# Softplus of the step size rebuilt as a clamped logarithm plus a short series, with the Pool residual subtractions of the B split widened to all partitions

A Trainium2 kernel in raw Bass, reviewed for correctness before it was run.

## The reference

~~~python
import numpy as np
import jax
import jax.numpy as jnp
def _softmax(x, axis=-1):
    return jax.nn.softmax(x, axis=axis)
def _gelu(x):
    return jax.nn.gelu(x, approximate=True)
def _silu(x):
    return jax.nn.silu(x)
def _sigmoid(x):
    return jax.nn.sigmoid(x)
def _layernorm(x, axis=-1, eps=1e-05):
    m = jnp.mean(x, axis=axis, keepdims=True)
    v = jnp.var(x, axis=axis, keepdims=True)
    return (x - m) / jnp.sqrt(v + eps)
def _scatter_add(tgt, idx, src, axis=0):
    return tgt.at[idx].add(src)
def _segment_sum(src, seg, n):
    return jax.ops.segment_sum(src, seg, n)
kernel_name = 'mk_adaln_d1_jaxref_r8_e0be88'
def setup_inputs(seed: int=0):
    np.random.seed(seed)
    _w = jnp.asarray
    def _L0_attn_setup():
        import jax, jax.numpy as jnp
        import numpy as np
        D_MODEL = 128
        D_INNER = 2 * D_MODEL
        D_STATE = 16
        D_CONV = 4
        DT_RANK = D_MODEL // 16
        B, L = (2, 128)
        def _causal_depthwise_conv(u, conv_w, conv_b):
            K = conv_w.shape[-1]
            u = jnp.pad(u, ((0, 0), (0, 0), (K - 1, 0)))
            y = jax.lax.conv_general_dilated(u, conv_w, window_strides=(1,), padding='VALID', dimension_numbers=('NCH', 'OIH', 'NCH'), feature_group_count=u.shape[1])
            return y + conv_b[None, :, None]
        def _selective_scan(u, delta, A, Bm, Cm, D_skip):
            dA = jnp.exp(jnp.einsum('ble,en->blen', delta, A))
            dBu = jnp.einsum('ble,bln,ble->blen', delta, Bm, u)
            def step(h, inp):
                dA_t, dBu_t, C_t = inp
                h = dA_t * h + dBu_t
                y_t = jnp.einsum('ben,bn->be', h, C_t)
                return (h, y_t)
            h0 = jnp.zeros((u.shape[0], A.shape[0], A.shape[1]), dtype=u.dtype)
            xs = (jnp.swapaxes(dA, 0, 1), jnp.swapaxes(dBu, 0, 1), jnp.swapaxes(Cm, 0, 1))
            _, ys = jax.lax.scan(step, h0, xs)
            y = jnp.swapaxes(ys, 0, 1)
            return y + u * D_skip[None, None, :]
        key = jax.random.key(seed)
        ks = jax.random.split(key, 12)
        s = lambda fan_in: 1.0 / np.sqrt(fan_in)
        x = jax.random.normal(ks[0], (B, L, D_MODEL), dtype=jnp.float32)
        W_in = jax.random.normal(ks[1], (D_MODEL, 2 * D_INNER), dtype=jnp.float32) * s(D_MODEL)
        conv_w = jax.random.normal(ks[2], (D_INNER, 1, D_CONV), dtype=jnp.float32) * s(D_CONV)
        conv_b = jax.random.normal(ks[3], (D_INNER,), dtype=jnp.float32) * 0.02
        W_xp = jax.random.normal(ks[4], (D_INNER, DT_RANK + 2 * D_STATE), dtype=jnp.float32) * s(D_INNER)
        W_dt = jax.random.normal(ks[5], (DT_RANK, D_INNER), dtype=jnp.float32) * s(DT_RANK)
        dt = jnp.exp(jax.random.uniform(ks[6], (D_INNER,)) * (np.log(0.1) - np.log(0.001)) + np.log(0.001))
        dt_bias = dt + jnp.log(-jnp.expm1(-dt))
        A_log = jnp.log(jnp.broadcast_to(jnp.arange(1, D_STATE + 1, dtype=jnp.float32), (D_INNER, D_STATE)))
        D_skip = jnp.ones((D_INNER,), dtype=jnp.float32)
        W_out = jax.random.normal(ks[7], (D_INNER, D_MODEL), dtype=jnp.float32) * s(D_INNER)
        return {'x': x, 'W_in': W_in, 'conv_w': conv_w, 'conv_b': conv_b, 'W_xp': W_xp, 'W_dt': W_dt, 'dt_bias': dt_bias, 'A_log': A_log, 'D_skip': D_skip, 'W_out': W_out}
    _L0_attn_in = _L0_attn_setup()
    def _L0_ffn_setup():
        import jax, jax.numpy as jnp
        import numpy as np
        D_MODEL = 128
        DEPTH = 8
        M = 2 ** DEPTH
        N_INTERNAL = M - 1
        B, T = (8, 512)
        def _leaf_probs(gate):
            BT = gate.shape[0]
            lp = jnp.ones((BT, M), dtype=gate.dtype)
            for level in range(DEPTH):
                n = 2 ** level
                half = M // (2 * n)
                g = gate[:, n - 1:2 * n - 1]
                f = jnp.stack([1.0 - g, g], axis=-1)
                f = jnp.broadcast_to(f[..., None], (BT, n, 2, half))
                lp = lp * f.reshape(BT, M)
            return lp
        key = jax.random.key(seed)
        ks = jax.random.split(key, 7)
        x = jax.random.normal(ks[0], (B, T, D_MODEL), dtype=jnp.float32)
        Wq = jax.random.normal(ks[1], (D_MODEL, D_MODEL), dtype=jnp.float32) * 0.02
        routers = jax.random.normal(ks[2], (N_INTERNAL, D_MODEL), dtype=jnp.float32) * 0.02
        leaf_keys = jax.random.normal(ks[3], (M, D_MODEL), dtype=jnp.float32) * 0.02
        leaf_values = jax.random.normal(ks[4], (M, D_MODEL), dtype=jnp.float32) * 0.02
        Wout_w = jax.random.normal(ks[5], (D_MODEL, D_MODEL), dtype=jnp.float32) * 0.02
        Wout_b = jax.random.normal(ks[6], (D_MODEL,), dtype=jnp.float32) * 0.02
        return {'x': x, 'Wq': Wq, 'routers': routers, 'leaf_keys': leaf_keys, 'leaf_values': leaf_values, 'Wout_w': Wout_w, 'Wout_b': Wout_b}
    _L0_ffn_in = _L0_ffn_setup()
    _L0_c = _w((lambda *s: np.random.randn(*s).astype(np.float32) * 0.05)(2, 128))
    _L0_wmod = _w((lambda *s: np.random.randn(*s).astype(np.float32) * 0.05)(128, 6 * 128) * 128 ** (-0.5))
    _d = {'L0_attn_x': _L0_attn_in['x'], 'L0_attn_W_in': _L0_attn_in['W_in'], 'L0_attn_conv_w': _L0_attn_in['conv_w'], 'L0_attn_conv_b': _L0_attn_in['conv_b'], 'L0_attn_W_xp': _L0_attn_in['W_xp'], 'L0_attn_W_dt': _L0_attn_in['W_dt'], 'L0_attn_dt_bias': _L0_attn_in['dt_bias'], 'L0_attn_A_log': _L0_attn_in['A_log'], 'L0_attn_D_skip': _L0_attn_in['D_skip'], 'L0_attn_W_out': _L0_attn_in['W_out'], 'L0_ffn_Wq': _L0_ffn_in['Wq'], 'L0_ffn_routers': _L0_ffn_in['routers'], 'L0_ffn_leaf_keys': _L0_ffn_in['leaf_keys'], 'L0_ffn_leaf_values': _L0_ffn_in['leaf_values'], 'L0_ffn_Wout_w': _L0_ffn_in['Wout_w'], 'L0_ffn_Wout_b': _L0_ffn_in['Wout_b'], 'L0_c': _L0_c, 'L0_wmod': _L0_wmod}
    _x0 = _d['L0_attn_x']
    _d['L0_attn_x'] = jax.random.normal(jax.random.fold_in(jax.random.key(seed), 1), (2, 2048, 128), dtype=_x0.dtype)
    del _x0
    return _d
def reference(L0_attn_x, L0_attn_W_in, L0_attn_conv_w, L0_attn_conv_b, L0_attn_W_xp, L0_attn_W_dt, L0_attn_dt_bias, L0_attn_A_log, L0_attn_D_skip, L0_attn_W_out, L0_ffn_Wq, L0_ffn_routers, L0_ffn_leaf_keys, L0_ffn_leaf_values, L0_ffn_Wout_w, L0_ffn_Wout_b, L0_c, L0_wmod):
    def _L0_attn_ref(x, W_in, conv_w, conv_b, W_xp, W_dt, dt_bias, A_log, D_skip, W_out):
        import jax, jax.numpy as jnp
        import numpy as np
        D_MODEL = 128
        D_INNER = 2 * D_MODEL
        D_STATE = 16
        D_CONV = 4
        DT_RANK = D_MODEL // 16
        B, L = (2, 128)
        def _causal_depthwise_conv(u, conv_w, conv_b):
            K = conv_w.shape[-1]
            u = jnp.pad(u, ((0, 0), (0, 0), (K - 1, 0)))
            y = jax.lax.conv_general_dilated(u, conv_w, window_strides=(1,), padding='VALID', dimension_numbers=('NCH', 'OIH', 'NCH'), feature_group_count=u.shape[1])
            return y + conv_b[None, :, None]
        def _selective_scan(u, delta, A, Bm, Cm, D_skip):
            dA = jnp.exp(jnp.einsum('ble,en->blen', delta, A))
            dBu = jnp.einsum('ble,bln,ble->blen', delta, Bm, u)
            def step(h, inp):
                dA_t, dBu_t, C_t = inp
                h = dA_t * h + dBu_t
                y_t = jnp.einsum('ben,bn->be', h, C_t)
                return (h, y_t)
            h0 = jnp.zeros((u.shape[0], A.shape[0], A.shape[1]), dtype=u.dtype)
            xs = (jnp.swapaxes(dA, 0, 1), jnp.swapaxes(dBu, 0, 1), jnp.swapaxes(Cm, 0, 1))
            _, ys = jax.lax.scan(step, h0, xs)
            y = jnp.swapaxes(ys, 0, 1)
            return y + u * D_skip[None, None, :]
        xz = x @ W_in
        xp, z = jnp.split(xz, 2, axis=-1)
        u = _causal_depthwise_conv(jnp.swapaxes(xp, 1, 2), conv_w, conv_b)
        u = jax.nn.silu(jnp.swapaxes(u, 1, 2))
        x_dbl = u @ W_xp
        dt_r, Bm, Cm = jnp.split(x_dbl, [DT_RANK, DT_RANK + D_STATE], axis=-1)
        delta = jax.nn.softplus(dt_r @ W_dt + dt_bias)
        A = -jnp.exp(A_log)
        y = _selective_scan(u, delta, A, Bm, Cm, D_skip)
        y = y * jax.nn.silu(z)
        return y @ W_out
    def _L0_ffn_ref(x, Wq, routers, leaf_keys, leaf_values, Wout_w, Wout_b):
        import jax, jax.numpy as jnp
        import numpy as np
        D_MODEL = 128
        DEPTH = 8
        M = 2 ** DEPTH
        N_INTERNAL = M - 1
        B, T = (8, 512)
        def _leaf_probs(gate):
            BT = gate.shape[0]
            lp = jnp.ones((BT, M), dtype=gate.dtype)
            for level in range(DEPTH):
                n = 2 ** level
                half = M // (2 * n)
                g = gate[:, n - 1:2 * n - 1]
                f = jnp.stack([1.0 - g, g], axis=-1)
                f = jnp.broadcast_to(f[..., None], (BT, n, 2, half))
                lp = lp * f.reshape(BT, M)
            return lp
        Bv, Tv, d = x.shape
        q = jnp.einsum('btd,ed->bte', x, Wq)
        q_flat = q.reshape(Bv * Tv, d)
        gate = jax.nn.sigmoid(q_flat @ routers.T)
        leaf_prob = _leaf_probs(gate)
        ret = (leaf_prob @ leaf_values).reshape(Bv, Tv, d)
        return jnp.einsum('btd,ed->bte', ret, Wout_w) + Wout_b
    x = L0_attn_x
    mod = (_silu(L0_c) @ L0_wmod).reshape(L0_c.shape[0], 6, 1, -1)
    sa, ca, ga, sb, cb, gb = (mod[:, 0], mod[:, 1], mod[:, 2], mod[:, 3], mod[:, 4], mod[:, 5])
    ga = (2 * (ga >= 0) - 1) * jnp.maximum(jnp.abs(ga), 0.25)
    gb = (2 * (gb >= 0) - 1) * jnp.maximum(jnp.abs(gb), 0.25)
    h = _layernorm(x, axis=-1) * (1 + ca) + sa
    x = x + ga * _L0_attn_ref(h, L0_attn_W_in, L0_attn_conv_w, L0_attn_conv_b, L0_attn_W_xp, L0_attn_W_dt, L0_attn_dt_bias, L0_attn_A_log, L0_attn_D_skip, L0_attn_W_out)
    h = _layernorm(x, axis=-1) * (1 + cb) + sb
    x = x + gb * _L0_ffn_ref(h, L0_ffn_Wq, L0_ffn_routers, L0_ffn_leaf_keys, L0_ffn_leaf_values, L0_ffn_Wout_w, L0_ffn_Wout_b)
    return x
_drawn_inputs = setup_inputs
def setup_inputs(seed=0):
    import zlib
    import numpy as np
    out = dict(_drawn_inputs(seed))
    spreads = {'L0_attn_D_skip': (1.0, 0.6)}
    factors = {'L0_attn_conv_b': 8.0,
     'L0_attn_W_xp': 3.651,
     'L0_attn_W_dt': 7.571,
     'L0_attn_dt_bias': 6.864,
     'L0_attn_A_log': 7.46,
     'L0_ffn_Wq': 64.0,
     'L0_ffn_routers': 64.0,
     'L0_ffn_leaf_values': 64.0,
     'L0_ffn_Wout_w': 64.0,
     'L0_ffn_Wout_b': 64.0}
    for name, (base, spread) in spreads.items():
        noise = np.random.default_rng([zlib.crc32(name.encode()), seed]).standard_normal(out[name].shape)
        drawn = base * np.exp(spread * noise) if base else spread * noise
        out[name] = jnp.asarray(drawn.astype(out[name].dtype))
    for name, factor in factors.items():
        out[name] = (out[name] * factor).astype(out[name].dtype)
    return out
~~~

## The kernel before

This version failed with a data race:

~~~text
RaceCondition: Serialization hazard (Pool instruction with Q7 core 0 reading SBUF partitions 96-111 then Pool instruction with Q7 core 6 reading SBUF partitions 96-111): the earlier instruction is Pool instruction #21 and engine Pool is only synchronized with Pool instructions through #20 when the current instruction issues; two Q7 cores both reading, or both writing, the same 16 SBUF partitions at the same time can corrupt data and hang the Pool engine (seen on trn2 hardware). Make the Pool engine wait for the earlier instruction's completion before it issues the current one.
Earlier instruction:
I-223 :  PL TensorTensor wait:S[b_mid_ready]>=1 out=[dt.float32@b_rest_set+49152:[[512, 32], [1, 512]]] in=[dt.float32@b_rest_set+49152:[[512, 32], [1, 512]], dt.bfloat16@b_parts_set+98304:[[1024, 32], [1, 512]]] op=AluOpType.subtract  update:S[b_rest2_ready]++1
Current instruction:
I-226 :  PL TensorTensor wait:S[silu_done]>=1 out=[dt.float32@du_set:[[2048, 128], [1, 512]]] in=[dt.float32@delta_set:[[2048, 128], [1, 512]], dt.float32@zu_set+1024:[[4096, 128], [1, 512]]] op=AluOpType.mult  update:S[du_ready]++1
~~~

Parts that the change does not touch are left out, as marked.

~~~python
import concourse.bass as bass
from concourse import mybir
from contextlib import ExitStack
def kernel_body(
    nc: bass.Bass,
    x: bass.AP,
    W_in: bass.AP,
    conv_w: bass.AP,
    conv_b: bass.AP,
    W_xp: bass.AP,
    W_dt: bass.AP,
    dt_bias: bass.AP,
    A_log: bass.AP,
    D_skip: bass.AP,
    W_out: bass.AP,
    Wq: bass.AP,
    routers: bass.AP,
    leaf_values: bass.AP,
    Wo: bass.AP,
    Wo_b: bass.AP,
    c: bass.AP,
    wmod: bass.AP,
    out: bass.AP,
):
    f32 = mybir.dt.float32
    bf16 = mybir.dt.bfloat16
    ALU = mybir.AluOpType
    ACT = mybir.ActivationFunctionType
    P = 128
    BATCH, L, DM = x.shape
    DI = W_out.shape[0]
    HALVES = DI // P
    R = W_dt.shape[0]
    N = (W_xp.shape[1] - R) // 2
    TAPS = conv_w.shape[2]
    HALO = TAPS - 1
    T = 512
    TILES = T // P
    CHUNKS = L // T
    GROUPS = BATCH * CHUNKS
    STEPS = N * HALVES
    K = GROUPS * STEPS
    NODES = routers.shape[0]
    LEAVES = leaf_values.shape[0]
    DEPTH = LEAVES.bit_length() - 1
    EPS = 1e-5
    GATE_MIN = 0.25
    QUARTERS = 4
    NQ = N // QUARTERS
    B_HI, C_ROW, DT_ROW, B_MID, B_LO = 0, N, 2 * N, 64, 96
    ONE_ROW = DT_ROW + R
    RB, RY, RD, RH, RM = 3, 3, 4, 4, 2
    AHEAD_EXP, AHEAD_FILL, AHEAD_DBU, LAG_SUM = 3, 2, 1, 3
    F_STATS, F_XHAT, F_TR, F_XP, F_CONV, F_Z = 0, 2, 3, (5, 6), (8, 10), (9, 10)
    F_SILU, F_XD, F_HI, F_R1, F_MID, F_R2, F_LO = 15, 17, 18, 19, 20, 21, 22
    F_DT, F_SP, F_DELTA, F_DU = (19, 20), (20, 21), (22, 24), (23, 25)
    T_GATE, T_OUT, T_ADD, T_STATS, T_XHAT, T_TR = (4, 5), 7, 8, 9, 10, 12
    T_NODE, T_TANH, T_SIG, T_LEAF, T_PT, T_FF, T_FIN = (13, 14), 15, 16, (18, 20, 22, 24), (27, 28), 30, 31
    JOBS = [("f", "tr", 0, F_TR), ("f", "xp", 0, F_XP[0]), ("f", "xp", 1, F_XP[1]), ("t", "out", 0, T_OUT),
            ("f", "z", 0, F_Z[0]), ("f", "z", 1, F_Z[1]), ("t", "tr", 0, T_TR), ("t", "node", 0, T_NODE[0]),
            ("t", "node", 1, T_NODE[1]), ("f", "xd", 0, F_XD), ("f", "dt", 0, F_DT[0]), ("f", "dt", 1, F_DT[1]),
            ("t", "pt", 0, T_PT[0]), ("t", "pt", 1, T_PT[1]), ("t", "ff", 0, T_FF)]
    BY_DVE = {"out", "dt", "ff"}
    job_at, freed_at, freed = {}, [], {"act": 0, "dve": 0}
    for g in range(-1, GROUPS + 1):
        for side, name, part, _ in JOBS:
            own = g + 1 if side == "f" else g - 1
            if 0 <= own < GROUPS:
                job_at[side, name, part, own] = len(freed_at)
                by = "dve" if name in BY_DVE else "act"
                freed[by] += 1
                freed_at.append((by, freed[by]))
    ctx = ExitStack()
    with ctx:
        def sb(name, shape, dt=f32):
            return ctx.enter_context(nc.sbuf_tensor(name, shape, dt))
        def sem(name):
            return ctx.enter_context(nc.semaphore(name))
        ident = sb("ident", [P, P])
        sel = sb("sel", [P, N, P], bf16)
        ones = sb("ones", [P, P])
        half_col = sb("half_col", [P, 1])
        one_at = sb("one_at", [P, 1])
        w_in = sb("w_in", [P, 2 * DI])
        w_xp = sb("w_xp", [P, HALVES, P])
        w_dt = sb("w_dt", [P, DI])
        w_out = sb("w_out", [P, HALVES, DM])
        wq = sb("wq", [P, DM])
        rout = sb("rout", [P, 2, DM])
        leafv = sb("leafv", [P, 2, DM])
        wo = sb("wo", [P, DM])
        wo_b = sb("wo_b", [1, DM])
        taps = sb("taps", [P, HALVES, TAPS])
        cbias = sb("cbias", [P, HALVES])
        dskip = sb("dskip", [P, HALVES])
        alog = sb("alog", [P, HALVES, N])
        a_neg = sb("a_neg", [P, HALVES, N])
        c_col = sb("c_col", [P, BATCH])
# ... lines 99 to 120 left out
        zu = sb("zu", [P, 2, 2 * HALVES, T])
        delta = sb("delta", [P, 2, HALVES, T])
        du = sb("du", [P, 2, HALVES, T])
        b_parts = sb("b_parts", [P, 2, T], bf16)
        f_bn = sb("f_bn", [P, TILES, 6])
        f_mv = sb("f_mv", [P, TILES, 2])
        f_ve = sb("f_ve", [P, TILES])
        f_rs = sb("f_rs", [P, TILES])
        f_xhat = sb("f_xhat", [P, TILES, DM])
        f_hT = sb("f_hT", [P, T])
        xpad = sb("xpad", [P, HALVES, HALO + T])
        xd = sb("xd", [P, T])
        b_rest = sb("b_rest", [P, T])
        sp_abs = sb("sp_abs", [P, HALVES, T])
        sp_e = sb("sp_e", [P, HALVES, T])
        sp_w = sb("sp_w", [P, HALVES, T])
        sp_ln = sb("sp_ln", [P, HALVES, T])
        yg = sb("yg", [P, HALVES, T])
        t_bn = sb("t_bn", [P, TILES, 6])
        t_mv = sb("t_mv", [P, TILES, 2])
        t_ve = sb("t_ve", [P, TILES])
        t_rs = sb("t_rs", [P, TILES])
        t_xhat = sb("t_xhat", [P, TILES, DM])
        t_hT = sb("t_hT", [P, T])
        th = sb("th", [P, TILES, LEAVES])
        go_r = sb("go_r", [P, TILES, LEAVES])
        go_l = sb("go_l", [P, TILES, LEAVES])
        prob = [sb(f"prob{i}", [P, TILES, LEAVES]) for i in range(2)]
        probT = sb("probT", [P, 2, T])
        bb = [ctx.enter_context(nc.psum_tensor(f"bb{i}", [P, T], f32)) for i in range(RB)]
        yb = [ctx.enter_context(nc.psum_tensor(f"yb{i}", [P, T], f32)) for i in range(RY)]
        mb = [ctx.enter_context(nc.psum_tensor(f"mb{i}", [P, T], f32)) for i in range(RM)]
        c_dram = nc.dram_tensor("c_dram", [GROUPS, N, T], f32, kind="Internal").ap()
# ... lines 154 to 175 left out
        s_job = sem("job_done")
        s_free = {"act": sem("job_read_by_act"), "dve": sem("job_read_by_dve")}
        s_fvar = sem("f_var_ready")
        s_frs = sem("f_rstd_ready")
        s_fxh = sem("f_xhat_ready")
        s_fhT = sem("f_hT_ready")
        s_xpad = sem("xp_copied")
        s_conv = sem("conv_done")
        s_silu = sem("silu_done")
        s_xd = sem("xd_ready")
        s_hi = sem("b_hi_ready")
        s_r1 = sem("b_rest1_ready")
        s_mid = sem("b_mid_ready")
        s_r2 = sem("b_rest2_ready")
        s_lo = sem("b_parts_ready")
        s_sp = sem("softplus_parts_ready")
        s_delta = sem("delta_ready")
        s_du = sem("du_ready")
        s_cst = sem("c_stored")
        s_cld = [sem(f"c_loaded{q}") for q in range(QUARTERS)]
        s_gate = sem("y_gated")
        s_add = sem("mamba_added")
        s_tvar = sem("t_var_ready")
        s_trs = sem("t_rstd_ready")
        s_txh = sem("t_xhat_ready")
        s_thT = sem("t_hT_ready")
        s_sig = sem("node_sigmoids_ready")
        s_prob = sem("leaf_probs_ready")
        s_pT = sem("probT_ready")
        s_fin = sem("out_ready")
        s_out = sem("out_stored")
        block = ctx.enter_context(nc.Block())
        def job(side, name, part, g):
            n = job_at[side, name, part, g]
            return n, mb[n % RM]
        def wait_job(eng, n):
            eng.wait_ge(s_job, n + 1)
        def wait_bank(eng, n):
            if n >= RM:
                by, count = freed_at[n - RM]
                eng.wait_ge(s_free[by], count)
        def saves(k):
            g, s = divmod(k, STEPS)
            per_batch = (CHUNKS - 1) * STEPS
            return (g // CHUNKS) * per_batch + (g % CHUNKS) * STEPS + (s if g % CHUNKS < CHUNKS - 1 else 0)
        n_weights = 0
        @block.sync
        def _(sp):
# ... lines 224 to 248 left out
            xp_v = W_xp.rearrange("(h p) j -> p h j", p=P)
            for row, first, count in ((B_HI, R, N), (C_ROW, R + N, N), (DT_ROW, 0, R), (B_MID, R, N), (B_LO, R, N)):
                load(w_xp[:, :, row:row + count], xp_v[:, :, first:first + count])
            sp.wait_ge(s_rt, 1)
# ... lines 253 to 256 left out
            for g in range(-1, GROUPS + 1):
                f, t = g + 1, g - 1
                if f < GROUPS:
                    sp.wait_ge(s_xd, f + 1)
                    sp.dma_start(c_dram[f, :, :], xd[C_ROW:C_ROW + N, :]).then_inc(s_cst, 16)
                    sp.wait_ge(s_cst, 16 * (f + 1))
                    for q in range(QUARTERS):
# ... lines 264 to 273 left out
            sp.wait_ge(s_out, 16 * GROUPS)
        @block.gpsimd
        def _(pool):
            seq = 0
            def chain(ins):
                nonlocal seq
                seq += 1
                ins.then_inc(s_pool, 1)
                pool.wait_ge(s_pool, seq)
            nc.gpsimd.memset(w_xp[:, :, :], 0.0).then_inc(s_wz, 1)
            nc.gpsimd.memset(rout[:, 1, :], 0.0).then_inc(s_rt, 1)
            chain(nc.gpsimd.memset(ident[:, :], 0.0))
            chain(nc.gpsimd.affine_select(out=ident[:, :], in_=ident[:, :], compare_op=ALU.not_equal, fill=1.0,
                                          base=0, pattern=[[-1, P]], channel_multiplier=1))
            chain(nc.gpsimd.memset(one_at[:, :], 0.0))
            chain(nc.gpsimd.affine_select(out=one_at[:, :], in_=one_at[:, :], compare_op=ALU.not_equal, fill=1.0,
                                          base=-ONE_ROW, pattern=[[0, 1]], channel_multiplier=1))
            nc.gpsimd.memset(half_col[:, :], 0.5)
            chain(nc.gpsimd.memset(ones[:, :], 1.0))
            nc.gpsimd.memset(xpad[:, :, 0:HALO], 0.0).then_inc(s_const, 1)
            chain(nc.gpsimd.memset(sel[:, :, :], 0.0))
            for first in (B_HI, B_MID, B_LO):
                chain(nc.gpsimd.affine_select(out=sel[:, :, :], in_=sel[:, :, :], compare_op=ALU.not_equal,
                                              fill=1.0, base=-first, pattern=[[-1, N], [0, P]],
                                              channel_multiplier=1))
            nc.gpsimd.memset(half_col[:, :], 0.5).then_inc(s_const, 1)
            def leaf_level(level):
                n = 1 << level
                dst = prob[level % 2][:, :, 0:2 * n].rearrange("p i (n two) -> p i n two", two=2)
                src = prob[(level + 1) % 2][:, :, 0:n]
                for side, go in ((0, go_l), (1, go_r)):
                    node = go[:, :, n - 1:2 * n - 1]
                    if level == 0:
                        last = nc.gpsimd.tensor_copy(dst[:, :, :, side], node)
                    else:
                        last = nc.gpsimd.tensor_tensor(dst[:, :, :, side], src, node, ALU.mult)
                    if side == 0:
                        last.then_inc(s_pool, 1)
                return last
            for g in range(-1, GROUPS + 1):
                f, t = g + 1, g - 1
                front, tail = f < GROUPS, t >= 0
                for s in range(STEPS):
                    if 0 <= g < GROUPS:
                        k, n = g * STEPS + s, s // HALVES
                        q = n // NQ
                        if s % (NQ * HALVES) == 0:
                            pool.wait_ge(s_cld[q], 16 * (g + 1))
                        pool.wait_ge(s_scan, k + 1)
                        if k >= RH:
                            pool.wait_ge(s_sum, k - RH + 1)
                        nc.gpsimd.tensor_tensor(hc[:, k % RH, :], h[:, k % RH, :], c_rows[:, q, n % NQ, :],
                                                ALU.mult).then_inc(s_hc, 1)
                    if front and s == F_R1:
                        pool.wait_ge(s_hi, f + 1)
                        nc.gpsimd.tensor_tensor(b_rest[B_MID:P, :], xd[B_MID:P, :], b_parts[B_MID:P, f % 2, :],
                                                ALU.subtract).then_inc(s_r1, 1)
                    if front and s == F_R2:
                        pool.wait_ge(s_r1, f + 1)
                        pool.wait_ge(s_mid, f + 1)
                        nc.gpsimd.tensor_tensor(b_rest[B_LO:P, :], b_rest[B_LO:P, :], b_parts[B_LO:P, f % 2, :],
                                                ALU.subtract).then_inc(s_r2, 1)
                    if front and s in F_DU:
                        half = F_DU.index(s)
                        pool.wait_ge(s_delta, HALVES * f + half + 1)
                        pool.wait_ge(s_silu, f + 1)
                        nc.gpsimd.tensor_tensor(du[:, f % 2, half, :], delta[:, f % 2, half, :],
                                                zu[:, f % 2, HALVES + half, :], ALU.mult).then_inc(s_du, 1)
                    if tail and s in T_LEAF:
                        if s == T_LEAF[0]:
                            pool.wait_ge(s_sig, t + 1)
                            levels = range(0, DEPTH - 3)
                        else:
                            levels = [DEPTH - 4 + T_LEAF.index(s)]
                        for level in levels:
                            if level:
                                pool.wait_ge(s_pool, seq)
                            if level == DEPTH - 1 and t >= 1:
                                wait_job(pool, job("t", "pt", 1, t - 1)[0])
                            last = leaf_level(level)
                            seq += 1
                            if level == DEPTH - 1:
                                last.then_inc(s_prob, 1)
                            else:
                                seq += 1
                                last.then_inc(s_pool, 1)
        @block.scalar
        def _(act):
            seq = 0
            def chain(ins):
                nonlocal seq
                seq += 1
                ins.then_inc(s_aseq, 1)
                act.wait_ge(s_aseq, seq)
            def rstd(var, out_, done, done_sem):
                act.wait_ge(var, done)
                chain(nc.scalar.activation(out_[0][:, :], out_[1][:, :], ACT.Ln))
                nc.scalar.activation(out_[0][:, :], out_[0][:, :], ACT.Exp, scale=-0.5).then_inc(done_sem, 1)
            act.wait_ge(s_w, 16 * n_weights)
            act.wait_ge(s_const, 2)
            nc.scalar.activation(c_silu[:, :], c_col[:, :], ACT.Silu).then_inc(s_csilu, 1)
            nc.scalar.preload_act_table_set("natural_log_exp_and_others")
            nc.scalar.activation(a_neg[:, :, :], alog[:, :, :], ACT.Exp).then_inc(s_aexp, 1)
            for g in range(-1, GROUPS + 1):
                f, t = g + 1, g - 1
                front, tail = f < GROUPS, t >= 0
                fb, tb = f // CHUNKS, t // CHUNKS
                for s in range(STEPS):
                    k = g * STEPS + s
                    ke = k + AHEAD_EXP
                    if 0 <= ke < K:
                        ge, se = divmod(ke, STEPS)
                        n, half = divmod(se, HALVES)
                        if ke >= RD:
                            act.wait_ge(s_scan, ke - RD + 1)
                            gs, ss = divmod(ke - RD, STEPS)
                            if gs % CHUNKS < CHUNKS - 1:
                                nc.scalar.activation(state[:, ss:ss + 1], h[:, (ke - RD) % RH, T - 1:T],
                                                     ACT.Copy).then_inc(s_save, 1)
                        if se < HALVES:
                            act.wait_ge(s_delta, HALVES * ge + half + 1)
                        if ke == 0:
                            act.wait_ge(s_aneg, 1)
                        nc.scalar.activation(dA[:, ke % RD, :], delta[:, ge % 2, half, :], ACT.Exp,
                                             scale=a_neg[:, half, n:n + 1]).then_inc(s_dA, 1)
                    if front and s == F_STATS:
                        rstd(s_fvar, (f_rs, f_ve), f + 1, s_frs)
                    if front and s == F_TR:
                        j, bank = job("f", "tr", 0, f)
                        wait_job(act, j)
                        nc.scalar.activation(f_hT[:, :], bank[:, :], ACT.Identity, scale=mod_col[:, 1, fb:fb + 1],
                                             bias=mod_col[:, 0, fb:fb + 1]).then_inc(s_fhT, 1)
                        act.wait_ge(s_fhT, f + 1)
                        act.sem_inc(s_free["act"], 1)
                    if front and s in F_XP:
                        half = F_XP.index(s)
                        j, bank = job("f", "xp", half, f)
                        wait_job(act, j)
                        if f:
                            act.wait_ge(s_conv, HALVES * (f - 1) + half + 1)
                        nc.scalar.activation(xpad[:, half, HALO:HALO + T], bank[:, :], ACT.Copy).then_inc(s_xpad, 1)
                        nc.scalar.activation(zu[:, f % 2, HALVES + half, :], bank[:, :], ACT.Identity,
                                             scale=taps[:, half, HALO:TAPS],
                                             bias=cbias[:, half:half + 1]).then_inc(s_free["act"], 1)
                    if front and s in F_Z:
                        half = F_Z.index(s)
                        j, bank = job("f", "z", half, f)
                        wait_job(act, j)
                        if f >= 2:
                            act.wait_ge(s_gate, HALVES * (f - 2) + half + 1)
                        nc.scalar.activation(zu[:, f % 2, half, :], bank[:, :], ACT.Copy).then_inc(s_free["act"], 1)
                    if front and s == F_SILU:
                        act.wait_ge(s_conv, HALVES * (f + 1))
                        act.wait_ge(s_free["act"], freed_at[job("f", "z", 1, f)[0]][1])
                        nc.scalar.activation(zu[:, f % 2, :, :], zu[:, f % 2, :, :], ACT.Silu).then_inc(s_silu, 1)
                    if tail and s == T_STATS:
                        rstd(s_tvar, (t_rs, t_ve), t + 1, s_trs)
                    if tail and s == T_TR:
                        j, bank = job("t", "tr", 0, t)
                        wait_job(act, j)
                        nc.scalar.activation(t_hT[:, :], bank[:, :], ACT.Identity, scale=mod_col[:, 4, tb:tb + 1],
                                             bias=mod_col[:, 3, tb:tb + 1]).then_inc(s_thT, 1)
                        act.wait_ge(s_thT, t + 1)
                        act.sem_inc(s_free["act"], 1)
                    if tail and s == T_TANH:
                        for part in range(2):
                            j, bank = job("t", "node", part, t)
                            wait_job(act, j)
                            nc.scalar.activation(th[:, 2 * part:2 * part + 2, :],
                                                 bank[:, :].rearrange("p (i n) -> p i n", n=LEAVES), ACT.Tanh,
                                                 scale=0.5).then_inc(s_free["act"], 1)
                    if s == T_TANH:
                        nc.scalar.preload_act_table_set("natural_log_exp_and_others")
                    if tail and s == T_SIG:
                        act.wait_ge(s_free["act"], freed_at[job("t", "node", 1, t)[0]][1])
                        if t:
                            act.wait_ge(s_prob, t)
                        chain(nc.scalar.activation(go_l[:, :, :], th[:, :, :], ACT.Identity, scale=-0.5,
                                                   bias=half_col[:, :]))
                        nc.scalar.activation(go_r[:, :, :], th[:, :, :], ACT.Identity, scale=0.5,
                                             bias=half_col[:, :]).then_inc(s_sig, 1)
                    if front and s == F_XD:
                        j, bank = job("f", "xd", 0, f)
                        wait_job(act, j)
                        if f:
                            act.wait_ge(s_cst, 16 * f)
                            act.wait_ge(s_r2, f)
                            wait_job(act, job("f", "dt", 1, f - 1)[0])
                        nc.scalar.activation(xd[:, :], bank[:, :], ACT.Identity, bias=one_at[:, :]).then_inc(s_xd, 1)
                        act.wait_ge(s_xd, f + 1)
                        act.sem_inc(s_free["act"], 1)
                    if front and s == F_HI:
                        if f >= 2:
                            act.wait_ge(s_fill, (f - 1) * STEPS)
                        nc.scalar.activation(b_parts[:, f % 2, :], xd[:, :], ACT.Copy).then_inc(s_hi, 1)
                    if front and s == F_MID:
                        act.wait_ge(s_r1, f + 1)
                        nc.scalar.activation(b_parts[B_MID:P, f % 2, :], b_rest[B_MID:P, :],
                                             ACT.Copy).then_inc(s_mid, 1)
                    if front and s == F_LO:
                        act.wait_ge(s_r2, f + 1)
                        nc.scalar.activation(b_parts[B_LO:P, f % 2, :], b_rest[B_LO:P, :],
                                             ACT.Copy).then_inc(s_lo, 1)
                    if front and s in F_SP:
                        half = F_SP.index(s)
                        j, bank = job("f", "dt", half, f)
                        wait_job(act, j)
                        if f:
                            act.wait_ge(s_delta, HALVES * (f - 1) + half + 1)
                        chain(nc.scalar.activation(sp_abs[:, half, :], bank[:, :], ACT.Abs))
                        chain(nc.scalar.activation(sp_e[:, half, :], sp_abs[:, half, :], ACT.Exp, scale=-1.0))
                        chain(nc.scalar.activation(sp_w[:, half, :], sp_e[:, half, :], ACT.Identity,
                                                   bias=ones[:, 0:1]))
                        nc.scalar.activation(sp_ln[:, half, :], sp_w[:, half, :], ACT.Ln).then_inc(s_sp, 1)
                    if tail and s in T_PT:
                        part = T_PT.index(s)
                        j, bank = job("t", "pt", part, t)
                        wait_job(act, j)
                        if t:
                            wait_job(act, job("t", "ff", 0, t - 1)[0])
                        nc.scalar.activation(probT[:, part, :], bank[:, :], ACT.Copy).then_inc(s_pT, 1)
                        act.wait_ge(s_pT, 2 * t + part + 1)
                        act.sem_inc(s_free["act"], 1)
        @block.tensor
        def _(pe):
            def transpose(dst, src):
                return nc.tensor.transpose(dst, src, ident[:, :])
            pe.wait_ge(s_w, 16 * n_weights)
            pe.wait_ge(s_const, 2)
# ... lines 503 to 525 left out
            def product(g, side, name, part):
                n, bank = job(side, name, part, g)
                b = g // CHUNKS
                wait_bank(pe, n)
# ... lines 530 to 533 left out
                elif name in ("xp", "z"):
                    pe.wait_ge(s_fhT, g + 1)
                    col = (HALVES * (name == "z") + part) * P
                    last = nc.tensor.matmul(bank[:, :], w_in[:, col:col + P], f_hT[:, :], start=True, stop=True)
                elif name == "xd":
                    pe.wait_ge(s_silu, g + 1)
                    for hh in range(HALVES):
                        last = nc.tensor.matmul(bank[:, :], w_xp[:, hh, :], zu[:, g % 2, HALVES + hh, :],
                                                start=hh == 0, stop=hh == HALVES - 1)
                elif name == "dt":
                    pe.wait_ge(s_xd, g + 1)
                    last = nc.tensor.matmul(bank[:, :], w_dt[DT_ROW:ONE_ROW + 1, part * P:(part + 1) * P],
                                            xd[DT_ROW:ONE_ROW + 1, :], start=True, stop=True)
                elif name == "out":
                    pe.wait_ge(s_gate, HALVES * (g + 1))
# ... lines 549 to 607 left out
        def _(dve):
            seq = 0
            def chain(ins):
                nonlocal seq
                seq += 1
# ... lines 613 to 623 left out
            dve.wait_ge(s_aexp, 1)
            v.tensor_scalar(a_neg[:, :, :], a_neg[:, :, :], -1.0, None, ALU.mult).then_inc(s_aneg, 1)
            dve.wait_ge(s_pre_pe, 1)
            chain(v.tensor_copy(mod_col[:, :, :], mb[0][:, 0:6 * BATCH].rearrange("p (m b) -> p m b", b=BATCH)))
# ... lines 628 to 645 left out
            for b in range(BATCH):
                for i in range(2):
                    v.tensor_tensor(w_out_g[:, b, i, :], w_out[:, i, :], gate_raw[:, b, 0, :], ALU.mult)
                    v.tensor_tensor(leaf_out_g[:, b, i, :], leaf_out[:, i, :], gate_raw[:, b, 1, :], ALU.mult)
                last = v.tensor_tensor(wo_b_g[0:1, b, :], wo_b[0:1, :], gate_raw[0:1, b, 1, :], ALU.mult)
            last.then_inc(s_wready, 1)
            def stats(g, bn, mv, ve, ready):
                for i in range(TILES):
                    last = v.bn_stats(bn[:, i, :], xs[:, g * TILES + i, :])
                chain(last)
                for i in range(TILES):
                    last = v.bn_aggr(mv[:, i, :], bn[:, i, :])
                chain(last)
                v.tensor_scalar(ve[:, :], mv[:, :, 1], EPS, None, ALU.add).then_inc(ready, 1)
            def normalise(g, mv, rs, rs_ready, xhat, ready):
                dve.wait_ge(rs_ready, g + 1)
                for i in range(TILES):
                    last = v.tensor_scalar(xhat[:, i, :], xs[:, g * TILES + i, :], mv[:, i, 0:1], rs[:, i:i + 1],
                                           ALU.subtract, ALU.mult)
                last.then_inc(ready, 1)
            for g in range(-1, GROUPS + 1):
                f, t = g + 1, g - 1
                front, tail = f < GROUPS, t >= 0
                for s in range(STEPS):
                    k = g * STEPS + s
                    kd = k + AHEAD_DBU
                    if 0 <= kd < K:
# ... lines 673 to 677 left out
                        v.tensor_tensor(bb[kd % RB][:, :], du[:, gd % 2, half, :], bb[kd % RB][:, :],
                                        ALU.mult).then_inc(s_dbu, 1)
                    if 0 <= k < K:
                        dve.wait_ge(s_dA, k + 1)
                        dve.wait_ge(s_dbu, k + 1)
                        if k >= RH:
                            dve.wait_ge(s_hc, k - RH + 1)
                            if saves(k - RH + 1):
                                dve.wait_ge(s_save, saves(k - RH + 1))
                        start = state[:, s:s + 1] if g % CHUNKS else 0.0
                        v.tensor_tensor_scan(h[:, k % RH, :], dA[:, k % RD, :], bb[k % RB][:, :], start,
                                             ALU.mult, ALU.add).then_inc(s_scan, 1)
                    if front and s == F_STATS:
                        dve.wait_ge(s_x, 16 * GROUPS if f else 16)
                        stats(f, f_bn, f_mv, f_ve, s_fvar)
                    if front and s == F_XHAT:
                        if f:
                            wait_job(dve, job("f", "tr", 0, f - 1)[0])
                        normalise(f, f_mv, f_rs, s_frs, f_xhat, s_fxh)
                    if front and s in F_CONV:
                        half = F_CONV.index(s)
                        acc = zu[:, f % 2, HALVES + half, :]
                        dve.wait_ge(s_xpad, HALVES * f + half + 1)
                        dve.wait_ge(s_free["act"], freed_at[job("f", "xp", half, f)[0]][1])
                        for tap in range(HALO):
                            chain(v.scalar_tensor_tensor(acc, xpad[:, half, tap:tap + T], taps[:, half, tap:tap + 1],
                                                         acc, ALU.mult, ALU.add))
                        if (f + 1) % CHUNKS:
                            last = v.tensor_copy(xpad[:, half, 0:HALO], xpad[:, half, T:T + HALO])
                        else:
                            last = v.memset(xpad[:, half, 0:HALO], 0.0)
                        last.then_inc(s_conv, 1)
                    if front and s in F_DELTA:
                        half = F_DELTA.index(s)
                        j, bank = job("f", "dt", half, f)
                        dve.wait_ge(s_sp, HALVES * f + half + 1)
                        chain(v.scalar_tensor_tensor(sp_w[:, half, :], sp_w[:, half, :], -1.0, sp_e[:, half, :],
                                                     ALU.add, ALU.subtract))
                        chain(v.tensor_tensor(sp_ln[:, half, :], sp_ln[:, half, :], sp_w[:, half, :], ALU.subtract))
                        v.scalar_tensor_tensor(delta[:, f % 2, half, :], bank[:, :], 0.0, sp_ln[:, half, :],
                                               ALU.max, ALU.add).then_inc(s_delta, 1)
                        dve.wait_ge(s_delta, HALVES * f + half + 1)
                        dve.sem_inc(s_free["dve"], 1)
                    if tail and s in T_GATE:
                        half = T_GATE.index(s)
                        hg = HALVES * t + half
                        dve.wait_ge(s_sum, t * STEPS + STEPS - HALVES + half + 1)
                        if t:
                            wait_job(dve, job("t", "out", 0, t - 1)[0])
                        v.tensor_tensor(yg[:, half, :], yb[hg % RY][:, :], zu[:, t % 2, half, :],
                                        ALU.mult).then_inc(s_gate, 1)
                    if tail and s == T_ADD:
                        j, bank = job("t", "out", 0, t)
                        wait_job(dve, j)
                        x1 = xs[:, t * TILES:(t + 1) * TILES, :]
                        v.tensor_tensor(x1, bank[:, :].rearrange("p (i d) -> p i d", d=DM), x1,
                                        ALU.add).then_inc(s_free["dve"], 1)
                        dve.wait_ge(s_free["dve"], freed_at[j][1])
                    if tail and s == T_STATS:
                        stats(t, t_bn, t_mv, t_ve, s_tvar)
                    if tail and s == T_XHAT:
                        if t:
                            wait_job(dve, job("t", "tr", 0, t - 1)[0])
                        normalise(t, t_mv, t_rs, s_trs, t_xhat, s_txh)
                    if tail and s == T_FIN:
                        j, bank = job("t", "ff", 0, t)
                        wait_job(dve, j)
                        x1 = xs[:, t * TILES:(t + 1) * TILES, :]
                        v.tensor_tensor(x1, bank[:, :].rearrange("p (i d) -> p i d", d=DM), x1,
                                        ALU.add).then_inc(s_fin, 1)
                        dve.wait_ge(s_fin, t + 1)
                        dve.sem_inc(s_free["dve"], 1)
_INS = ["L0_attn_x", "L0_attn_W_in", "L0_attn_conv_w", "L0_attn_conv_b", "L0_attn_W_xp", "L0_attn_W_dt",
        "L0_attn_dt_bias", "L0_attn_A_log", "L0_attn_D_skip", "L0_attn_W_out", "L0_ffn_Wq", "L0_ffn_routers",
        "L0_ffn_leaf_values", "L0_ffn_Wout_w", "L0_ffn_Wout_b", "L0_c", "L0_wmod"]
_OUTS = [((2, 2048, 128), "float32")]
def kernel(**inputs):
    import numpy as _np
    import concourse.bacc as _bacc
    from concourse import mybir as _mybir
    from concourse.bass_utils import run_bass_kernel_spmd as _run
    nc = _bacc.Bacc("TRN2", target_bir_lowering=False, num_devices=1)
    arrays, args = {}, []
    for name in _INS:
        a = _np.ascontiguousarray(inputs[name])
        arrays[f"in_{name}_dram"] = a
        args.append(nc.dram_tensor(f"in_{name}_dram", a.shape, _mybir.dt.from_np(a.dtype), kind="ExternalInput").ap())
    for i, (shape, dtype) in enumerate(_OUTS):
        dt = _mybir.dt.from_np(_np.dtype(dtype))
        args.append(nc.dram_tensor(f"out_{i}_dram", shape, dt, kind="ExternalOutput").ap())
    kernel_body(nc, *args)
# ... lines 769 to 772 left out
~~~

## The change

The kernel runs one adaLN block: a Mamba-style selective scan, then a soft-tree FFN, software-pipelined by hand over eight groups of 512 tokens. This version computes `log1p(exp(-|x|))` so that very small step sizes keep full relative accuracy. Below a knee of 2^-5 a four-term series carries the value; above it `Ln` does, and `knee_ln` joins the two pieces. The Pool subtractions that form the mid and low bf16 parts of B now run on all 128 partitions, so each Q7 core stays on its own 16 partitions and the reported Pool hazard goes away.

~~~diff
--- before.py
+++ after.py
@@ -1,4 +1,5 @@
+import math
 import concourse.bass as bass
 from concourse import mybir
 from contextlib import ExitStack
 def kernel_body(
@@ -43,8 +44,10 @@
     NODES = routers.shape[0]
     LEAVES = leaf_values.shape[0]
     DEPTH = LEAVES.bit_length() - 1
     EPS = 1e-5
+    THETA = 2.0 ** -5
+    KNEE = -math.log(THETA)
     GATE_MIN = 0.25
     QUARTERS = 4
     NQ = N // QUARTERS
     B_HI, C_ROW, DT_ROW, B_MID, B_LO = 0, N, 2 * N, 64, 96
@@ -52,9 +55,9 @@
     RB, RY, RD, RH, RM = 3, 3, 4, 4, 2
     AHEAD_EXP, AHEAD_FILL, AHEAD_DBU, LAG_SUM = 3, 2, 1, 3
     F_STATS, F_XHAT, F_TR, F_XP, F_CONV, F_Z = 0, 2, 3, (5, 6), (8, 10), (9, 10)
     F_SILU, F_XD, F_HI, F_R1, F_MID, F_R2, F_LO = 15, 17, 18, 19, 20, 21, 22
-    F_DT, F_SP, F_DELTA, F_DU = (19, 20), (20, 21), (22, 24), (23, 25)
+    F_DT, F_SP, F_POLY, F_DELTA, F_DU = (19, 20), 21, (23, 24), 25, (25, 26)
     T_GATE, T_OUT, T_ADD, T_STATS, T_XHAT, T_TR = (4, 5), 7, 8, 9, 10, 12
     T_NODE, T_TANH, T_SIG, T_LEAF, T_PT, T_FF, T_FIN = (13, 14), 15, 16, (18, 20, 22, 24), (27, 28), 30, 31
     JOBS = [("f", "tr", 0, F_TR), ("f", "xp", 0, F_XP[0]), ("f", "xp", 1, F_XP[1]), ("t", "out", 0, T_OUT),
             ("f", "z", 0, F_Z[0]), ("f", "z", 1, F_Z[1]), ("t", "tr", 0, T_TR), ("t", "node", 0, T_NODE[0]),
@@ -79,8 +82,12 @@
         ident = sb("ident", [P, P])
         sel = sb("sel", [P, N, P], bf16)
         ones = sb("ones", [P, P])
         half_col = sb("half_col", [P, 1])
+        third_col = sb("third_col", [P, 1])
+        knee_col = sb("knee_col", [P, 1])
+        neg_knee_col = sb("neg_knee_col", [P, 1])
+        knee_ln = sb("knee_ln", [P, 1])
         one_at = sb("one_at", [P, 1])
         w_in = sb("w_in", [P, 2 * DI])
         w_xp = sb("w_xp", [P, HALVES, P])
         w_dt = sb("w_dt", [P, DI])
@@ -132,9 +139,9 @@
         xd = sb("xd", [P, T])
         b_rest = sb("b_rest", [P, T])
         sp_abs = sb("sp_abs", [P, HALVES, T])
         sp_e = sb("sp_e", [P, HALVES, T])
-        sp_w = sb("sp_w", [P, HALVES, T])
+        sp_t = sb("sp_t", [P, HALVES, T])
         sp_ln = sb("sp_ln", [P, HALVES, T])
         yg = sb("yg", [P, HALVES, T])
         t_bn = sb("t_bn", [P, TILES, 6])
         t_mv = sb("t_mv", [P, TILES, 2])
@@ -187,9 +194,10 @@
         s_r1 = sem("b_rest1_ready")
         s_mid = sem("b_mid_ready")
         s_r2 = sem("b_rest2_ready")
         s_lo = sem("b_parts_ready")
-        s_sp = sem("softplus_parts_ready")
+        s_poly = sem("softplus_series_ready")
+        s_sp = sem("softplus_ln_ready")
         s_delta = sem("delta_ready")
         s_du = sem("du_ready")
         s_cst = sem("c_stored")
         s_cld = [sem(f"c_loaded{q}") for q in range(QUARTERS)]
@@ -288,8 +296,11 @@
             chain(nc.gpsimd.memset(one_at[:, :], 0.0))
             chain(nc.gpsimd.affine_select(out=one_at[:, :], in_=one_at[:, :], compare_op=ALU.not_equal, fill=1.0,
                                           base=-ONE_ROW, pattern=[[0, 1]], channel_multiplier=1))
             nc.gpsimd.memset(half_col[:, :], 0.5)
+            nc.gpsimd.memset(third_col[:, :], 1.0 / 3.0)
+            nc.gpsimd.memset(knee_col[:, :], KNEE)
+            nc.gpsimd.memset(neg_knee_col[:, :], -KNEE)
             chain(nc.gpsimd.memset(ones[:, :], 1.0))
             nc.gpsimd.memset(xpad[:, :, 0:HALO], 0.0).then_inc(s_const, 1)
             chain(nc.gpsimd.memset(sel[:, :, :], 0.0))
             for first in (B_HI, B_MID, B_LO):
@@ -325,14 +336,14 @@
                         nc.gpsimd.tensor_tensor(hc[:, k % RH, :], h[:, k % RH, :], c_rows[:, q, n % NQ, :],
                                                 ALU.mult).then_inc(s_hc, 1)
                     if front and s == F_R1:
                         pool.wait_ge(s_hi, f + 1)
-                        nc.gpsimd.tensor_tensor(b_rest[B_MID:P, :], xd[B_MID:P, :], b_parts[B_MID:P, f % 2, :],
+                        nc.gpsimd.tensor_tensor(b_rest[:, :], xd[:, :], b_parts[:, f % 2, :],
                                                 ALU.subtract).then_inc(s_r1, 1)
                     if front and s == F_R2:
                         pool.wait_ge(s_r1, f + 1)
                         pool.wait_ge(s_mid, f + 1)
-                        nc.gpsimd.tensor_tensor(b_rest[B_LO:P, :], b_rest[B_LO:P, :], b_parts[B_LO:P, f % 2, :],
+                        nc.gpsimd.tensor_tensor(b_rest[:, :], b_rest[:, :], b_parts[:, f % 2, :],
                                                 ALU.subtract).then_inc(s_r2, 1)
                     if front and s in F_DU:
                         half = F_DU.index(s)
                         pool.wait_ge(s_delta, HALVES * f + half + 1)
@@ -372,8 +383,10 @@
             act.wait_ge(s_w, 16 * n_weights)
             act.wait_ge(s_const, 2)
             nc.scalar.activation(c_silu[:, :], c_col[:, :], ACT.Silu).then_inc(s_csilu, 1)
             nc.scalar.preload_act_table_set("natural_log_exp_and_others")
+            chain(nc.scalar.activation(knee_ln[:, :], ident[:, 0:1], ACT.Exp, scale=0.0, bias=neg_knee_col[:, :]))
+            chain(nc.scalar.activation(knee_ln[:, :], knee_ln[:, :], ACT.Ln, bias=ones[:, 0:1]))
             nc.scalar.activation(a_neg[:, :, :], alog[:, :, :], ACT.Exp).then_inc(s_aexp, 1)
             for g in range(-1, GROUPS + 1):
                 f, t = g + 1, g - 1
                 front, tail = f < GROUPS, t >= 0
@@ -473,19 +486,28 @@
                     if front and s == F_LO:
                         act.wait_ge(s_r2, f + 1)
                         nc.scalar.activation(b_parts[B_LO:P, f % 2, :], b_rest[B_LO:P, :],
                                              ACT.Copy).then_inc(s_lo, 1)
-                    if front and s in F_SP:
-                        half = F_SP.index(s)
-                        j, bank = job("f", "dt", half, f)
-                        wait_job(act, j)
+                    if front and s == F_SP:
                         if f:
-                            act.wait_ge(s_delta, HALVES * (f - 1) + half + 1)
-                        chain(nc.scalar.activation(sp_abs[:, half, :], bank[:, :], ACT.Abs))
-                        chain(nc.scalar.activation(sp_e[:, half, :], sp_abs[:, half, :], ACT.Exp, scale=-1.0))
-                        chain(nc.scalar.activation(sp_w[:, half, :], sp_e[:, half, :], ACT.Identity,
-                                                   bias=ones[:, 0:1]))
-                        nc.scalar.activation(sp_ln[:, half, :], sp_w[:, half, :], ACT.Ln).then_inc(s_sp, 1)
+                            act.wait_ge(s_delta, HALVES * f)
+                        for half in range(HALVES):
+                            j, bank = job("f", "dt", half, f)
+                            wait_job(act, j)
+                            last = nc.scalar.activation(sp_abs[:, half, :], bank[:, :], ACT.Abs)
+                        chain(last)
+                        chain(nc.scalar.activation(sp_t[:, :, :], sp_abs[:, :, :], ACT.Relu,
+                                                   bias=neg_knee_col[:, :]))
+                        nc.scalar.activation(sp_e[:, :, :], sp_t[:, :, :], ACT.Exp, scale=-1.0,
+                                             bias=neg_knee_col[:, :])
+                        chain(nc.scalar.activation(sp_abs[:, :, :], sp_abs[:, :, :], ACT.Relu, scale=-1.0,
+                                                   bias=knee_col[:, :]))
+                        nc.scalar.activation(sp_t[:, :, :], sp_e[:, :, :], ACT.Identity, scale=-0.25,
+                                             bias=third_col[:, :]).then_inc(s_poly, 1)
+                        chain(nc.scalar.activation(sp_abs[:, :, :], sp_abs[:, :, :], ACT.Exp,
+                                                   bias=neg_knee_col[:, :]))
+                        nc.scalar.activation(sp_ln[:, :, :], sp_abs[:, :, :], ACT.Ln,
+                                             bias=ones[:, 0:1]).then_inc(s_sp, 1)
                     if tail and s in T_PT:
                         part = T_PT.index(s)
                         j, bank = job("t", "pt", part, t)
                         wait_job(act, j)
@@ -706,19 +728,27 @@
                             last = v.tensor_copy(xpad[:, half, 0:HALO], xpad[:, half, T:T + HALO])
                         else:
                             last = v.memset(xpad[:, half, 0:HALO], 0.0)
                         last.then_inc(s_conv, 1)
-                    if front and s in F_DELTA:
-                        half = F_DELTA.index(s)
-                        j, bank = job("f", "dt", half, f)
-                        dve.wait_ge(s_sp, HALVES * f + half + 1)
-                        chain(v.scalar_tensor_tensor(sp_w[:, half, :], sp_w[:, half, :], -1.0, sp_e[:, half, :],
-                                                     ALU.add, ALU.subtract))
-                        chain(v.tensor_tensor(sp_ln[:, half, :], sp_ln[:, half, :], sp_w[:, half, :], ALU.subtract))
-                        v.scalar_tensor_tensor(delta[:, f % 2, half, :], bank[:, :], 0.0, sp_ln[:, half, :],
-                                               ALU.max, ALU.add).then_inc(s_delta, 1)
-                        dve.wait_ge(s_delta, HALVES * f + half + 1)
-                        dve.sem_inc(s_free["dve"], 1)
+                    if front and s in F_POLY:
+                        if s == F_POLY[0]:
+                            dve.wait_ge(s_poly, f + 1)
+                            chain(v.tensor_tensor(sp_t[:, :, :], sp_t[:, :, :], sp_e[:, :, :], ALU.mult))
+                            chain(v.scalar_tensor_tensor(sp_t[:, :, :], sp_t[:, :, :], -0.5, sp_e[:, :, :],
+                                                         ALU.add, ALU.mult))
+                        else:
+                            chain(v.scalar_tensor_tensor(sp_t[:, :, :], sp_t[:, :, :], 1.0, sp_e[:, :, :],
+                                                         ALU.add, ALU.mult))
+                            dve.wait_ge(s_sp, f + 1)
+                            chain(v.scalar_tensor_tensor(sp_ln[:, :, :], sp_ln[:, :, :], knee_ln[:, :],
+                                                         sp_t[:, :, :], ALU.subtract, ALU.add))
+                    if front and s == F_DELTA:
+                        for half in range(HALVES):
+                            j, bank = job("f", "dt", half, f)
+                            v.scalar_tensor_tensor(delta[:, f % 2, half, :], bank[:, :], 0.0, sp_ln[:, half, :],
+                                                   ALU.max, ALU.add).then_inc(s_delta, 1)
+                        dve.wait_ge(s_delta, HALVES * (f + 1))
+                        dve.sem_inc(s_free["dve"], 2)
                     if tail and s in T_GATE:
                         half = T_GATE.index(s)
                         hg = HALVES * t + half
                         dve.wait_ge(s_sum, t * STEPS + STEPS - HALVES + half + 1)
~~~

## The check

The check is the build for the chip, then a run in the instruction-level simulator with its race detector on. The run must end, and the outputs must be finite and agree with the reference within bounds. The ways it can end:

A. it passes
B. a data race: two accesses to the same memory (SBUF, PSUM or DRAM) that nothing orders, a PSUM bank conflict among them
C. a semaphore race: a wait that different increments can meet, or an increment or clear that is not ordered with a wait and can change what the wait sees
D. deadlock or hang: instructions wait on each other for ever, whether the build finds the cycle, the simulator stops, or the run times out
E. NaN or inf turns up in an output or on the way
F. wrong values: finite, but they differ from the reference by more than the check allows
G. a read of memory that was never written or still holds another tile's data, or an access out of bounds
H. the build refuses the kernel: no space, an operand or instruction that the hardware rules do not allow, or a check of the builder such as low-precision accumulation
I. the chip stops the program with an error

## The review, before the run

**Reported Pool hazard.** The old F_R2 instruction started at partition 96 and put core 0 on partitions 96-111; the following `du` product put core 6 there. Between them the subtractions now use `b_rest[:, :]`, `xd[:, :]` and `b_parts[:, f % 2, :]`. Every other Pool instruction shown (`hc`, `du`, `leaf_level`, memsets, `affine_select`) also spans 128 partitions. This matches the Trainium skill's "GPSIMD Engine Reference", where core k owns partitions 16k to 16k+15.

**Widened operands.**
- `xd` and `b_parts` are written on all partitions by F_XD and F_HI, so nothing unwritten is read.
- F_R1 waits `s_hi`, F_R2 waits `s_r1` and `s_mid`, and F_LO waits `s_r2`.
- Rewriting `xd` waits `s_r2`, which follows the Pool read of `xd`.
- The extra rows of `b_rest` are finite. ACT copies rows 64-127 for mid, and F_LO copies only 96-127, so the parts are unchanged.

**ACT softplus buffers.**
- `chain(last)` after the two Abs covers half 0 by in-order completion.
- `sp_e` has no increment, but the chained Relu behind it is waited on before Identity reads `sp_e` and overwrites `sp_t`.
- `sp_abs` is chained before Exp and again before Ln.
- Reuse in the next trip waits `act.wait_ge(s_delta, HALVES * f)`, which follows every DVE read of `sp_t`, `sp_e` and `sp_ln`.

**DVE side.**
- `s_poly` and `s_sp` each rise once per f, and the waits are `f + 1`.
- Each polynomial step is chained, as is the `sp_ln` combine before F_DELTA.
- `knee_ln` is chained on ACT before `s_aexp`, and DVE waits for that at the start.
- The PSUM read of the dt bank is ordered through ACT's `wait_job`, the transitive route the old F_DELTA used.

**Bank release.** `dve.sem_inc(s_free["dve"], 2)` replaces two increments of one. DVE frees in the order out (step 8), dt0 and dt1 (25), ff (31), matching `freed_at`. The wait for pt0 is met when the count jumps past it. The job pt0 is issued at step 27, so both dt banks stay intact until then.

**Deadlock.**
- ACT step 21 needs PE step 20 and DVE scan 20.
- DVE step 23 needs ACT 21. The scan at DVE step 25 needs `dA` from ACT 22.
- Pool `du` at 25 and 26 follows F_DELTA at 25.
- ACT first needs the new delta at step 29, and DVE first needs `du` at step 31. No cycle appears.

**Constants and space.** The three new columns are memset before the final `s_const` increment, and ACT waits for 2. Four `[P, 1]` tensors are small, and `sp_t` replaces `sp_w`. Relu should need no extra table switch, since the skill page "ScalarE: Activation LUTs" says cheap functions appear in every set.

**Numerics.** `sp_e` is min(e, θ) and the last `sp_abs` is max(e, θ). The DVE steps give e(1 + e(-1/2 + e(1/3 - e/4))). The truncation error at θ is about 2^-25/5, or 6e-9, against 0.031. Above the knee the rounding of |x| against 3.466 costs about 2e-7 relative.

Below the knee, `sp_ln - knee_ln` must be exactly zero. `A` reaches about 9.6e8, so a residue of one ulp (about 2e-9) would move an exponent by nearly 2. Both sides evaluate `Exp` of -KNEE from the same bias column, then `Ln` with bias 1. Relu gives an exact zero on one side and `scale=0.0` gives it on the other, so the cancellation holds.

**Least trust.** That exact cancellation deserves the least trust. Next come the tail and scan code past step 23 of the first trip, which the earlier run never reached. Traced there: `prob` reuse is ordered through `s_sig`, `state` through `s_save`, and `go_l`/`go_r` through `s_prob`. These hold.

Chances: A 70%, B 9%, C 2%, D 4%, E 2%, F 7%, G 1%, H 4%, I 1%.

Forecast: A.

## The result

The version passed the check.

## Why

**Pool core mapping.** The earlier run decides this one. In its error text the F_R2 operand starts at `b_rest_set+49152`. With 512 elements per row that is partition 96, over 32 partitions, and core 0 served partitions 96-111. The `du` product spans 128 partitions, so core 6 served the same 96-111. Pool's waits in between, on `s_delta` and `s_silu`, do not follow the completion of F_R2.

Both subtractions now read and write all 128 partitions, for example `b_rest[:, :], xd[:, :], b_parts[:, f % 2, :]`. Every Pool instruction shown then gives each core the same 16 partitions.

Widening F_R2 alone would have left a second case. For g >= 0 an `hc` product is issued just before F_R1 in the same step. `pool.wait_ge(s_hi, f + 1)` does not order it against a subtraction starting at partition 64. That variant was not run.

**The wider write.** F_R2 now also overwrites `b_rest` rows 64-95, which F_MID reads. `pool.wait_ge(s_mid, f + 1)` orders that. Rows 0-63 hold finite leftovers that no ACT copy reads.

**Softplus scratch.** ACT Identity overwrites `sp_t` after the `sp_e` Exp has read it. That Exp has no increment of its own. The chained Relu behind it on the same engine closes the gap. Next trip, `act.wait_ge(s_delta, HALVES * f)` covers both halves. ACT has already met that count by then, since its `dA` Exps at steps 29 and 30 of the trip before wait for the two halves of delta.

**dt banks.** DVE reads `bank` with no `wait_job`. The order runs from `s_job` to ACT's Abs, then `s_poly`, then DVE. Release is `dve.sem_inc(s_free["dve"], 2)` after `dve.wait_ge(s_delta, HALVES * (f + 1))`.

In trip g = -1 the jobs are numbered 0 to 7, with dt as 6 and 7, so their release counts are 1 and 2. In trip g = 0, job 9 (xp half 0) waits for count 2. An increment of 1 would leave the count at 1. The next DVE increment is F_DELTA of g = 0, which comes after job 9 and depends on it, so the kernel would hang (not run).

**Exact cancellation.** Below the knee, Relu of `KNEE - |x|` is 0, so `sp_abs` becomes Exp of `neg_knee_col`. `knee_ln` reaches the same Exp argument through `scale=0.0`. Both then pass `Ln` with `bias=ones[:, 0:1]`, so `sp_ln - knee_ln` is zero and the series alone remains.

This matters because A reaches 16^7.46, about 9.6e8. One ulp near 0.0308 is 1.9e-9, and their product is about 1.8 in an exponent. A `knee_ln` taken from Python's `math.log1p` could have differed by such an ulp (not run).

**Schedule.** F_DELTA moved to step 25 and `du` to steps 25 and 26. ACT first needs the new delta at step 29 and DVE first needs `du` at step 31.

**Not settled.** The earlier version stopped at the race, so its softplus was never compared with the reference. Nothing shown tells whether the series was needed for the values. No run separates the two changes.

## On a chip

The Trainium skill's page "ScalarE: Activation LUTs" gives Exp as a table with measured errors up to 165 ULP for inputs in [1, 2) and the affine as one single-rounding FMA. By that account the two knee paths see the same argument and should still cancel exactly. Nothing shown gives the size of the error of the Exp and Ln tables elsewhere, multiplied by an A of up to about 9.6e8.

## The review in hindsight

The forecast was right. The deciding step was to check every Pool instruction shown, beyond the pair in the error text, and find that each now "spans 128 partitions". That closed the reported hazard for later trips as well.

The second useful step was to follow both knee paths to the same Exp and Ln inputs and to size a one-ulp residue against A. The release count of 2 was compared with `freed_at` in order.

One real flaw: the scan and tail code past the earlier failure was closed in a single sentence ("`prob` reuse is ordered through `s_sig`, `state` through `s_save`, and `go_l`/`go_r` through `s_prob`") with no line quoted. A reader cannot check that claim from the review. For `prob`, the chain is that ACT waits for the pt jobs of tail t before it reaches the next `s_sig`, which Pool waits for before level 0.

## What to carry to other kernels

When a race report names two Pool instructions with different start partitions, list every other Pool instruction and its partition range. Giving elementwise Pool instructions the same full range keeps each core on its own 16 partitions. Check then that the added rows are written before they are read, and that every reader of the rows now overwritten is still ordered. When a value is formed by subtracting a constant that must cancel exactly, compute the constant through the same instructions and operands. When several releases are merged into one increment, recount it against every later wait.
